# A change to a kernel

A Trainium2 kernel in Tile for eight cores. Each change is traced through the code before it is run; then its result is given, and at the end why.

## The inputs

From the reference program:

~~~python
kernel_name = 'mk_conv_preact_d2_conv_nhwc64_e7ce08'
_drawn_inputs = setup_float32
def setup_float32(seed: int = 0):
    np.random.seed(seed)
    _w = jnp.asarray
    def _rec_inputs():
        import jax
        import jax.numpy as jnp
        _gk = jax.random.key(0)
        x = -0.000125 + 0.9999 * jax.random.normal(jax.random.fold_in(_gk, 1), (8, 256, 256, 64), jnp.float32)
        return x
    x = _rec_inputs()
    def _L0_conv_setup():
        import jax, jax.numpy as jnp
        import numpy as np
        MODES = 12
        IN_C = 64
        OUT_C = 64
        key = jax.random.key(0)
        k1, k2, k3 = jax.random.split(key, 3)
        x = jax.random.normal(k1, (8, 256, 256, IN_C), dtype=jnp.float32)
        w_real = jax.random.normal(k2, (IN_C, OUT_C, MODES, MODES), dtype=jnp.float32) * 0.01
        w_imag = jax.random.normal(k3, (IN_C, OUT_C, MODES, MODES), dtype=jnp.float32) * 0.01
        return {'x': x, 'w_real': w_real, 'w_imag': w_imag}
    _L0_conv_all = _L0_conv_setup()
    _L0_conv_in = {k: v for k, v in _L0_conv_all.items() if k in ('w_real', 'w_imag', )}
    del _L0_conv_all
    def _L1_conv_setup():
        import jax, jax.numpy as jnp
        import numpy as np
        M0F, M0B, M1 = (16, 16, 17)
        key = jax.random.key(0)
        k1, k2, k3 = jax.random.split(key, 3)
        X = jax.random.normal(k1, (16, 128, 128, 64), dtype=jnp.float32)
        kernel_re = jax.random.uniform(k2, (32, 17, 64, 64), dtype=jnp.float32)
        kernel_im = jax.random.uniform(k3, (32, 17, 64, 64), dtype=jnp.float32)
        return {'X': X, 'kernel_re': kernel_re, 'kernel_im': kernel_im}
    _L1_conv_all = _L1_conv_setup()
    _L1_conv_in = {k: v for k, v in _L1_conv_all.items() if k in ('kernel_re', 'kernel_im', )}
    del _L1_conv_all
    return {
        "x": x,
        "L0_conv_w_real": _L0_conv_in["w_real"],
        "L0_conv_w_imag": _L0_conv_in["w_imag"],
        "L1_conv_kernel_re": _L1_conv_in["kernel_re"],
        "L1_conv_kernel_im": _L1_conv_in["kernel_im"],
    }
def setup_float32(seed=0):
    import zlib
    import numpy as np
    out = dict(_drawn_inputs(seed))
    spreads = {}
    factors = {'L0_conv_w_real': 4.281, 'L0_conv_w_imag': 4.268}
    for name, (base, spread) in spreads.items():
        noise = np.random.default_rng([zlib.crc32(name.encode()), seed]).standard_normal(out[name].shape)
        drawn = base * np.exp(spread * noise) if base else spread * noise
        out[name] = jnp.asarray(drawn.astype(out[name].dtype))
    for name, factor in factors.items():
        out[name] = (out[name] * factor).astype(out[name].dtype)
    return out
def setup_inputs():
    return {k: jnp.asarray(v).astype(jnp.bfloat16) for k, v in setup_float32(0).items()}
~~~

## The kernel

This version passes the check below.

~~~python
import ml_dtypes
import numpy as np
from concourse import bass, mybir
from concourse.libnrt import PhysicalAddress, get_dma_mask_from_physical, logical_to_physical_core_id
BF = mybir.dt.bfloat16
F32 = mybir.dt.float32
ALU = mybir.AluOpType
ACT = mybir.ActivationFunctionType
ET = mybir.EngineType
AX = mybir.AxisListType
N2 = 65536
GROUPS = [(0, 1), (2, 3, 4), (5, 6, 7)]
NG = len(GROUPS)
def input_shard_spec():
    return {"x": (None, None, ("core_a", "core_b", "hbm"), None)}
def _modes(s):
    if s == 0:
        return [0, 8, -16, -8], [("c", 0), ("s", 16), ("c", 8), ("s", 8), ("c", 16)]
    return [s, s + 8, -s, -(s + 8)], [("c", s), ("s", s), ("c", s + 8), ("s", s + 8), None]
def _hval(comp):
    h = np.arange(256)
    if comp is None:
        return np.zeros(256)
    t = 2 * np.pi * comp[1] * h / 256
    return np.cos(t) if comp[0] == "c" else np.sin(t)
def _offsets(cols):
    off, o = {}, 0
    for k, n in cols.items():
        off[k] = (o, o + n)
        o += n
    return off, o
_SIZES = sorted({len(g) for g in GROUPS})
_BF = {"hf": 80, "wfb": 136, "hi": 512, "idn": 128, "ones": 1}
_FF = {"pm": 64, "gm": 64, "f0": 1, "eps": 1}
for _n in _SIZES:
    _BF.update({f"cb{_n}": 32 * _n, f"wi{_n}": 32 * _n})
    _FF.update({f"selt{_n}": 2 * _n, f"cf{_n}": 24 * _n, f"cfz{_n}": 24 * _n, f"cz{_n}": 8 * _n,
                f"fd{_n}": 2 * _n, f"fx{_n}": 4 * _n, f"fz{_n}": 2 * _n, f"mask{_n}": 4 * _n})
def _tables():
    bo, bn = _offsets(_BF)
    fo, fn = _offsets(_FF)
    tb = np.zeros((8, 128, bn))
    tf = np.zeros((8, 128, fn), np.float32)
    hf = np.zeros((256, 8, 5))
    hi = np.zeros((8, 5, 256))
    for s in range(8):
        _, hc = _modes(s)
        for a in range(5):
            hf[:, s, a] = _hval(hc[a])
            hi[s, a] = _hval(hc[a])
    hf = hf.reshape(2, 128, 40).transpose(1, 0, 2).reshape(128, 80)
    hi = hi.reshape(40, 256)
    nn = np.arange(17)
    for s in range(8):
        ms, hc = _modes(s)
        def put(name, v):
            v = np.asarray(v).reshape(np.shape(v)[0], -1)
            tab, off = (tb, bo) if name in bo else (tf, fo)
            assert v.shape[1] == off[name][1] - off[name][0], name
            tab[s, : v.shape[0], off[name][0] : off[name][1]] = v
        w = 32 * s + np.arange(32)
        cs = np.stack([np.cos(2 * np.pi * np.outer(w, nn) / 256), np.sin(2 * np.pi * np.outer(w, nn) / 256)], -1)
        wfb = np.zeros((32, 4, 17, 2, 4))
        for c in range(4):
            wfb[:, c, :, :, c] = cs
        comb = np.zeros((2, 5, 4, 2))
        cf = np.zeros((4, 3, 2))
        for j, m in enumerate(ms):
            ac = hc.index(("c", abs(m)))
            sg = 1.0 if m >= 0 else -1.0
            comb[0, ac, j, 0] += 1
            comb[1, ac, j, 1] -= 1
            cf[j, 2 if ac == 4 else 0] = [1, -1]
            if m != 0:
                as_ = hc.index(("s", abs(m)))
                comb[0, as_, j, 1] -= sg
                comb[1, as_, j, 0] -= sg
                cf[j, 1] = [-sg, -sg]
        up_comb = np.stack([-comb[..., 1], comb[..., 0]], -1)
        lo, up = np.zeros((4, 2)), np.zeros((4, 2))
        for p in range(2):
            lo[p] = up[p] = 0.5
            lo[2 + p], up[2 + p] = [0.5, -0.5], [-0.5, 0.5]
        if s == 0:
            lo[0], up[0], lo[2], up[2] = [1, 0], [0, 1], 0, 0
        half = lambda a, b: np.concatenate([np.repeat(a.reshape(1, -1), 64, 0), np.repeat(b.reshape(1, -1), 64, 0)])
        f0 = 1.0 if s == 0 else 0.0
        g = np.kron(np.eye(32), np.ones((2, 2)))
        put("hf", hf)
        put("wfb", wfb.reshape(128, 136))
        hi2 = np.zeros((2, 40, 2, 256))
        for ch in range(2):
            hi2[ch, :, ch] = hi
        put("hi", hi2.reshape(80, 512))
        put("idn", np.eye(128))
        put("ones", np.ones((128, 1)))
        put("pm", np.concatenate([g, g]))
        put("gm", g)
        put("f0", np.full((128, 1), f0))
        put("eps", np.full((128, 1), 1e-5))
        for n in _SIZES:
            dup = lambda v: np.repeat(np.asarray(v, float)[..., None], n, -1)
            cb = np.zeros((n, 8, 5, 2, 2, 4, 2, n))
            wi = np.zeros((n, 17, 2, n, 32))
            for b in range(n):
                for hf_, c in enumerate((comb, up_comb)):
                    cb[b, :, :, hf_, :, :, :, b] = c.transpose(1, 0, 2, 3)[None]
                wi[b, :, :, b, :] = cs.transpose(1, 2, 0)
            put(f"cb{n}", cb.reshape(40 * n, 32 * n))
            put(f"wi{n}", wi.reshape(34 * n, 32 * n))
            put(f"selt{n}", np.tile(np.eye(2 * n), (8, 1)))
            put(f"cf{n}", half(dup(cf), dup(cf)) / 1.0)
            put(f"cfz{n}", half(dup(cf), dup(cf)) / N2)
            put(f"cz{n}", half(dup(lo), dup(up)) / 2)
            put(f"fd{n}", half(dup([f0, 0]), dup([0, f0])))
            put(f"fx{n}", -0.5 * half(dup([f0, 0, 0, f0]), dup([0, f0, -f0, 0])))
            put(f"fz{n}", half(dup([0.5 * f0 / N2, -0.5 * f0 / N2]), np.zeros(2 * n)))
            put(f"mask{n}", np.tile(dup([1.0, 1.0] + [1.0 if s < 4 else 0.0] * 2).reshape(1, -1), (128, 1)))
    return tb.astype(ml_dtypes.bfloat16), tf, bo, fo
def kernel(tc, ins, outs):
    nc = tc.nc
    x, out = ins["x"], outs[0]
    wre, wim = ins["L0_conv_w_real"], ins["L0_conv_w_imag"]
    kre, kim = ins["L1_conv_kernel_re"], ins["L1_conv_kernel_im"]
    tb_np, tf_np, bo, fo = _tables()
    tb_d = nc.inline_tensor(tb_np, name="tab_bf")
    tf_d = nc.inline_tensor(tf_np, name="tab_f")
    pid = nc.sync.partition_id()
    sync_dep = mybir.DependencyInfo(mybir.DependencyClass.Sync, mybir.DependencyReason.DATA)
    from contextlib import ExitStack
    with ExitStack() as es:
        P = lambda name, bufs=1, **kw: es.enter_context(tc.tile_pool(name=name, bufs=bufs, **kw))
        big = P("big")
        fw = P("fw", 2)
        fw1 = P("fw1")
        mx = P("mx", 2)
        ps = P("ps", 2, space=bass.MemoryType.PSUM)
        ps1 = P("ps1", 2, space=bass.MemoryType.PSUM)
        tb = big.tile([128, tb_np.shape[2]], BF, name="tb")
        tf = big.tile([128, tf_np.shape[2]], F32, name="tf")
        B = lambda k, p=128: tb[0:p, bo[k][0]:bo[k][1]]
        F = lambda k, p=128: tf[0:p, fo[k][0]:fo[k][1]]
        xt = [big.tile([128, 2, 2048], BF, name=f"xt{b}") for b in range(8)]
        slots = [big.tile([128, 2048], BF, name=f"slot{s}") for s in range(7)]
        cm = [big.tile([128, 2560], BF, name=f"cm{g}") for g in range(NG)]
        sr = [big.tile([16 * len(GROUPS[g]), 64], F32, name=f"sr{g}") for g in range(NG)]
        tr = [big.tile([16 * len(GROUPS[g]), 64], F32, name=f"tr{g}") for g in range(NG)]
        kt = big.tile([128, 4, 1152], BF, name="kt")
        ks = big.tile([128, 2, 2, 17, 64], BF, name="ks")
        w0r = big.tile([128, 2, 64, 12], BF, name="w0r")
        w0 = big.tile([128, 2, 12, 2, 64], BF, name="w0")
        cols = [big.tile([128, 2 * len(GROUPS[g])], F32, name=f"col{g}") for g in range(NG)]
        warm = big.tile([128, 1], F32, name="warm")
        issued = []
        def load(o, i, depth=3):
            d = nc.sync.dma_start(out=o, in_=i)
            if len(issued) >= depth:
                tc.add_manual_dep(d.ins, issued[-depth].ins.name, sync_dep, reason="bounded queue")
            issued.append(d)
        def load_x(b):
            for a in range(2):
                load(xt[b][:, a], x[b, a * 128:(a + 1) * 128].rearrange("h w c -> h (w c)"))
        def load_w():
            for p in range(2):
                for ri, w in enumerate((wre, wim)):
                    m = pid if p == 0 else (pid + 8) % 12
                    load(w0r[64 * ri:64 * ri + 64, p], w[:, :, bass.ds(m, 1), :].rearrange("c o m n -> c o (m n)"))
        def load_k():
            rows = {(0, 0): pid, (0, 1): 16 + (16 - pid) % 16, (1, 0): pid + 8, (1, 1): 24 - pid}
            for p in range(2):
                for pp in range(2):
                    for ri, k in enumerate((kre, kim)):
                        load(ks[64 * pp:64 * pp + 64, p, ri],
                             k[bass.ds(rows[p, pp], 1)].rearrange("x y i j -> (x y i) j").rearrange("(p k) j -> p k j", k=17))
        load(xt[0][:, 0], x[0, 0:128].rearrange("h w c -> h (w c)"))
        load(tb[:], tb_d[bass.ds(pid, 1)].rearrange("s p c -> (s p) c"))
        load(xt[0][:, 1], x[0, 128:256].rearrange("h w c -> h (w c)"))
        load(tf[:], tf_d[bass.ds(pid, 1)].rearrange("s p c -> (s p) c"))
        load_x(1)
        load_k()
        load_w()
        load_x(2)
        for b in range(3, 8):
            load_x(b)
        nc.scalar.activation(out=warm[:], in_=F("eps"), func=ACT.Sqrt)
        cc = es.enter_context(tc.collective(
            replica_groups=[list(range(8))], sems=3 * NG + 8,
            shared_outs=[t[:] for t in (*slots, *cm, *sr, *tr)]))
        sem_a, sem_t, sem_d = cc.sems[0:NG], cc.sems[NG:2 * NG], cc.sems[2 * NG:3 * NG]
        arr, credit = cc.sems[3 * NG:3 * NG + 7], cc.sems[3 * NG + 7]
        due = [0] * NG
        def prep_w():
            for p in range(2):
                (nc.scalar.copy if p == 0 else nc.vector.tensor_copy)(
                    out=w0[:, p], in_=w0r[:, p].rearrange("c o n -> c n o").unsqueeze(2).to_broadcast([128, 12, 2, 64]))
        def prep_k():
            for lo in range(0, 17, 4):
                hi = min(17, lo + 4)
                t = ps.tile([128, 4, 2, 128], BF, name="kps", tag="wf")
                for n in range(lo, hi):
                    for p in range(2):
                        for r in range(2):
                            nc.tensor.transpose(t[64 * r:64 * r + 64, n - lo, p, :], ks[:, p, r, n], B("idn"))
                for p in range(2):
                    o = kt[:, p::2, 0:1088].rearrange("k h (q n) -> k n h q", n=17)[:, lo:hi]
                    i = t[:, 0:hi - lo, p].rearrange("k n (h q) -> k n h q", h=2)
                    if p == 0:
                        nc.scalar.activation(out=o, in_=i, func=ACT.Copy, scale=2.0 / N2)
                    else:
                        nc.vector.tensor_scalar(out=o, in0=i, scalar1=2.0 / N2, scalar2=None, op0=ALU.mult)
        class Forward:
            def __init__(self, g, i):
                self.g, self.i, self.nb, self.xb = g, i, len(GROUPS[g]), xt[GROUPS[g][i]]
            def hdft(self, a):
                if a == 0:
                    self.fp = [ps.tile([128, 8, 40], F32, name="fps", tag="f1") for _ in range(2)]
                for cg in range(16):
                    nc.tensor.matmul(self.fp[cg // 8][:, cg % 8], lhsT=self.xb[:, a, cg:2048:16],
                                     rhs=B("hf")[:, 40 * a:40 * a + 40], start=a == 0 and cg % 8 == 0, stop=a == 1,
                                     skip_group_check=True)
            def hcopy(self):
                self.f1 = fw.tile([128, 16, 40], BF, name="f1")
                nc.vector.tensor_copy(out=self.f1[:, 0:8], in_=self.fp[0][:])
                nc.scalar.copy(out=self.f1[:, 8:16], in_=self.fp[1][:])
                self.ms = fw.tile([40, 34, 64], BF, name="ms")
            def wdft(self, lo, hi):
                for t in range(lo, hi):
                    q0, n = 3 * t, min(3, 16 - 3 * t)
                    wp = ps.tile([40, 3, 34, 4], F32, name="wps", tag="wf")
                    for q in range(n):
                        nc.tensor.matmul(wp[:, q].rearrange("s n c -> s (n c)"), lhsT=self.f1[:, q0 + q], rhs=B("wfb"),
                                         start=True, stop=True)
                    o = self.ms[:].rearrange("s n (c q) -> s q n c", c=4)[:, q0:q0 + n]
                    (nc.vector.tensor_copy if t % 2 else nc.scalar.copy)(out=o, in_=wp[:, 0:n])
            def send(self):
                due[self.g] += cc.remote_dma_broadcast_einops(
                    cm[self.g][40 * self.i:40 * self.i + 40, 0:2176], self.ms[:].rearrange("s n c -> s (n c)"),
                    remote_sem=sem_a[self.g], rearrange="R (S a) f -> S (R a) f", sizes={"a": 5})
            def square(self, a, eng):
                if a == 0:
                    self.sq = [None, None]
                sq = self.sq[a] = fw.tile([128, 2048], BF, name=f"sq{a}")
                if eng is nc.scalar:
                    nc.scalar.activation(out=sq[:], in_=self.xb[:, a], func=ACT.Square)
                else:
                    eng.tensor_mul(out=sq[:], in0=self.xb[:, a], in1=self.xb[:, a])
            def sums(self, a, sq):
                if a == 0 and not sq:
                    self.sps = ps1.tile([128, 512], F32, name="sps", tag="sums")
                src = self.sq[a] if sq else self.xb[:, a]
                c = 0 if sq else 1
                for q in range(16):
                    nc.tensor.matmul(self.sps[:, c:c + 1], lhsT=src[:, 128 * q:128 * q + 128], rhs=B("ones"),
                                     start=a == 0 and not sq and q == 0, stop=a == 1 and q == 15, skip_group_check=True)
            def col(self):
                nc.vector.tensor_copy(out=cols[self.g][:, self.i::self.nb], in_=self.sps[:, 0:2])
            def spectrum(self):
                self.hdft(0)
                self.hdft(1)
                self.hcopy()
                self.wdft(0, 6)
                self.send()
            def power(self):
                self.square(0, nc.scalar)
                self.square(1, nc.vector)
                for sq in (0, 1):
                    for a in range(2):
                        self.sums(a, sq)
                self.col()
        def stats(g):
            nb = len(GROUPS[g])
            sp2 = ps1.tile([128, 512], F32, name="sp2", tag="sums")
            nc.tensor.matmul(sp2[0:2 * nb, 0:64], lhsT=cols[g][:], rhs=F("pm"), start=True, stop=True)
            ss = mx.tile([2 * nb, 64], F32, name=f"ss{nb}", tag="ss")
            nc.vector.tensor_copy(out=ss[:], in_=sp2[0:2 * nb, 0:64])
            due[g] += cc.remote_dma_broadcast_einops(sr[g][:], ss[:], remote_sem=sem_a[g], repeat="R b f -> S (R b) f")
        def norm(nb, sxx, sx):
            msq = mx.tile([128, nb], F32, name=f"msq{nb}", tag="msq")
            nc.vector.scalar_tensor_tensor(out=msq[:], in0=sx, scalar=(0.5 / N2) ** 2, in1=sx, op0=ALU.mult, op1=ALU.mult)
            var = mx.tile([128, nb], F32, name=f"var{nb}", tag="var")
            nc.vector.scalar_tensor_tensor(out=var[:], in0=sxx, scalar=0.5 / N2, in1=msq[:], op0=ALU.mult, op1=ALU.subtract)
            sd = mx.tile([128, nb], F32, name=f"sd{nb}", tag="sd")
            nc.scalar.activation(out=sd[:], in_=var[:], func=ACT.Sqrt, bias=F("eps"))
            rs = mx.tile([128, nb], F32, name=f"rs{nb}", tag="rs")
            nc.vector.reciprocal(out=rs[:], in_=sd[:])
            return rs
        halves = [slice(0, 64), slice(64, 128)]
        keep = {}
        def change(g, nb, T, zv, xv):
            t1 = T([64, 12, 2, 2, nb], F32, "t1")
            nc.vector.scalar_tensor_tensor(out=t1[:].rearrange("k n p r b -> k n (p r b)"),
                                           in0=zv[0:64].rearrange("k n p r b -> k n (p r b)"), scalar=0.25,
                                           in1=xv[0:64, 0:12, 0:2].rearrange("k n p r b -> k n (p r b)"), op0=ALU.mult, op1=ALU.add)
            pr = T([64, 50, nb], F32, "pr")
            nc.vector.scalar_tensor_tensor(out=pr[:, 0:48], in0=zv[0:64].rearrange("k n p r b -> k (n p r) b"),
                                           scalar=2.0 / N2, in1=t1[:].rearrange("k n p r b -> k (n p r) b"),
                                           op0=ALU.mult, op1=ALU.mult)
            nc.vector.tensor_mul(out=pr[:, 48:50], in0=zv[0:64, 0, 0], in1=F(f"fz{nb}", 64).rearrange("k (r b) -> k r b", r=2))
            nc.vector.tensor_mul(out=pr[:, 48:50], in0=pr[:, 48:50], in1=zv[0:64, 0, 0])
            t2 = T([64, 2 * nb], F32, "t2")
            nc.vector.tensor_reduce(out=t2[:, 0:nb], in_=pr[:].rearrange("k e b -> k b e"), axis=AX.X, op=ALU.add)
            nc.vector.tensor_scalar(out=t2[:, nb:2 * nb], in0=zv[0:64, 0, 0, 0], scalar1=F("f0", 64), scalar2=None, op0=ALU.mult)
            tp = ps.tile([128, 512], F32, name="tp", tag="mix")
            nc.tensor.matmul(tp[0:2 * nb, 0:64], lhsT=t2[:], rhs=F("gm", 64), start=True, stop=True)
            tsd = T([2 * nb, 64], F32, "tsd")
            nc.vector.tensor_copy(out=tsd[:], in_=tp[0:2 * nb, 0:64])
            inc = cc.remote_dma_broadcast_einops(tr[g][:], tsd[:], remote_sem=sem_t[g], repeat="R k f -> S (R k) f")
            keep[g] = (inc,)
        def mix_a(g):
            nb = len(GROUPS[g])
            T = lambda shape, dt, name: mx.tile(shape, dt, name=f"{name}{nb}", tag=name)
            cc.wait_inc(sem_a[g], due[g], acquire=[cm[g][:], sr[g][:]])
            rv = cm[g][0:40 * nb, 0:2176].rearrange("k (n u c) -> k n u c", n=17, u=2)
            xp = ps.tile([128, 17, 4, 2, nb], F32, name="xp", tag="mix")
            w = 8 * nb
            for n in range(17):
                for u in range(2):
                    for i, h in enumerate(halves):
                        nc.tensor.matmul(xp[h, n].rearrange("k j r b -> k (j r b)"), lhsT=rv[:, n, u],
                                         rhs=B(f"cb{nb}", 40 * nb)[:, w * (2 * i + u):w * (2 * i + u) + w], start=u == 0, stop=u == 1)
            stp = ps.tile([128, 512], F32, name="stp", tag="mix")
            for h in halves:
                nc.tensor.matmul(stp[h, 0:2 * nb], lhsT=sr[g][:], rhs=F(f"selt{nb}", 16 * nb), start=True, stop=True)
            xh = T([128, 12, 2, 2, 2, nb], BF, "xh")
            nc.scalar.copy(out=xh[:, :, :, 0].rearrange("k n p r b -> k n p (r b)"),
                           in_=xp[:, 0:12, 0:2].rearrange("k n p r b -> k n p (r b)"))
            nc.vector.tensor_scalar(out=xh[:, :, :, 1, 0], in0=xp[:, 0:12, 0:2, 1], scalar1=-1.0, scalar2=None, op0=ALU.mult)
            nc.vector.tensor_copy(out=xh[:, :, :, 1, 1], in_=xp[:, 0:12, 0:2, 0])
            xv = T([128, 17, 4, 2, nb], F32, "xv")
            nc.scalar.copy(out=xv[:], in_=xp[:])
            st = T([128, 2 * nb], F32, "st")
            nc.vector.tensor_copy(out=st[:], in_=stp[:, 0:2 * nb])
            dc = T([128, 2, 2, nb], F32, "dc")
            nc.vector.tensor_mul(out=dc[:].rearrange("k i r b -> k (i r) b"), in0=F(f"fx{nb}").rearrange("k (e b) -> k e b", e=4),
                                 in1=st[:, nb:2 * nb].unsqueeze(1).to_broadcast([128, 4, nb]))
            nc.vector.tensor_add(out=xh[:, 0, 0, 0], in0=dc[:, 0], in1=xp[:, 0, 0])
            nc.vector.tensor_sub(out=xh[:, 0, 0, 1, 0], in0=dc[:, 1, 0], in1=xp[:, 0, 0, 1])
            nc.vector.tensor_add(out=xh[:, 0, 0, 1, 1], in0=dc[:, 1, 1], in1=xp[:, 0, 0, 0])
            zp = ps.tile([128, 12, 2, 2, 2 * nb], F32, name="zp", tag="mix")
            for n in list(range(1, 12)) + [0]:
                for p in (1, 0):
                    nc.tensor.matmul(zp[:, n, p].rearrange("k i e -> k (i e)"), lhsT=w0[:, p, n].rearrange("k d o -> k (d o)"),
                                     rhs=xh[:, n, p].rearrange("k i r b -> k (i r b)"), start=True, stop=True)
            rs = norm(nb, st[:, 0:nb], st[:, nb:2 * nb])
            rm = T([128, 2, 2 * nb], F32, "rm")
            nc.vector.tensor_mul(out=rm[:].rearrange("k p (r b) -> k (p r) b", r=2), in0=F(f"mask{nb}").rearrange("k (e b) -> k e b", e=4),
                                 in1=rs[:].unsqueeze(1).to_broadcast([128, 4, nb]))
            zv = T([128, 12, 2, 2, nb], F32, "zv")
            for i, h in enumerate(halves):
                nc.vector.tensor_mul(out=zv[h].rearrange("k n p r b -> k n p (r b)"), in0=zp[h, :, :, i],
                                     in1=rm[h].unsqueeze(1).to_broadcast([64, 12, 2, 2 * nb]))
                if i == 0:
                    change(g, nb, T, zv, xv)
            keep[g] += (st, xv, zv)
        def mix_x(g):
            nb = len(GROUPS[g])
            T = lambda shape, dt, name: mx.tile(shape, dt, name=f"{name}{nb}", tag=name)
            inc, st, xv, zv = keep[g]
            nc.vector.scalar_tensor_tensor(out=xv[:, 1:12, 0:2].rearrange("k n p r b -> k n (p r b)"),
                                           in0=zv[:, 1:12].rearrange("k n p r b -> k n (p r b)"), scalar=0.5,
                                           in1=xv[:, 1:12, 0:2].rearrange("k n p r b -> k n (p r b)"), op0=ALU.mult, op1=ALU.add)
            z0 = T([128, 2, 4 * nb], F32, "z0")
            nc.vector.tensor_mul(out=z0[:], in0=zv[:, 0].rearrange("k p r b -> k (p r b)").unsqueeze(1).to_broadcast([128, 2, 4 * nb]),
                                 in1=F(f"cz{nb}").rearrange("k (q e) -> k q e", q=2))
            x0 = xv[:, 0].rearrange("k j r b -> k (j r b)")
            nc.vector.scalar_tensor_tensor(out=x0, in0=x0, scalar=0.5, in1=z0[:].rearrange("k q e -> k (q e)"),
                                           op0=ALU.mult, op1=ALU.add)
            zd = T([64, 12, 2, 2, 2 * nb], BF, "zd")
            for p in range(2):
                nc.vector.tensor_mul(
                    out=zd[:, :, p], in0=zv[0:64, :, p].rearrange("k n r b -> k n (r b)").unsqueeze(2).to_broadcast([64, 12, 2, 2 * nb]),
                    in1=F(f"cfz{nb}", 64).rearrange("k (j t e) -> k j t e", j=4, t=3)[:, p, 0:2].unsqueeze(1).to_broadcast([64, 12, 2, 2 * nb]))
            keep[g] = st, xv, zd, inc
        def mix_b(g):
            nb = len(GROUPS[g])
            T = lambda shape, dt, name: mx.tile(shape, dt, name=f"{name}{nb}", tag=name)
            st, xv, zd, inc = keep[g]
            cc.wait_inc(sem_t[g], inc, acquire=[tr[g][:]])
            tq = ps.tile([128, 512], F32, name="tq", tag="mix")
            for h in halves:
                nc.tensor.matmul(tq[h, 0:2 * nb], lhsT=tr[g][:], rhs=F(f"selt{nb}", 16 * nb), start=True, stop=True)
            s1 = T([128, 2 * nb], F32, "s1")
            nc.vector.tensor_add(out=s1[:], in0=tq[:, 0:2 * nb], in1=st[:])
            rs1 = norm(nb, s1[:, 0:nb], s1[:, nb:2 * nb])
            dc1 = T([128, 2, nb], F32, "dc1")
            nc.vector.tensor_mul(out=dc1[:], in0=F(f"fd{nb}").rearrange("k (r b) -> k r b", r=2),
                                 in1=s1[:, nb:2 * nb].unsqueeze(1).to_broadcast([128, 2, nb]))
            nc.vector.scalar_tensor_tensor(out=xv[:, 0, 0], in0=dc1[:], scalar=-0.25, in1=xv[:, 0, 0], op0=ALU.mult, op1=ALU.add)
            cfr = T([128, 4, 3, 2 * nb], F32, "cfr")
            nc.vector.tensor_mul(out=cfr[:].rearrange("k j t (r b) -> k (j t r) b", b=nb),
                                 in0=F(f"cf{nb}").rearrange("k (q b) -> k q b", b=nb),
                                 in1=rs1[:].unsqueeze(1).to_broadcast([128, 24, nb]))
            xw = T([128, 4, 17, 3, 2 * nb], BF, "xw")
            for j in (2, 0, 1, 3):
                nt = 3 if j == 2 else 2
                nc.vector.tensor_mul(out=xw[:, j, :, 0:nt],
                                     in0=xv[:, :, j].rearrange("k n r b -> k n (r b)").unsqueeze(2).to_broadcast([128, 17, nt, 2 * nb]),
                                     in1=cfr[:, j, 0:nt].unsqueeze(1).to_broadcast([128, 17, nt, 2 * nb]))
            yq = ps.tile([128, 17, 5, 2 * nb], F32, name="yp", tag="mix")
            yp = yq[0:64]
            for j in (2, 0, 1, 3):
                nt = 3 if j == 2 else 2
                t0 = 3 * (j % 2)
                for n in range(17):
                    nc.tensor.matmul(yq[:, n, t0:t0 + nt].rearrange("k t e -> k (t e)"), lhsT=kt[:, j, 64 * n:64 * n + 128],
                                     rhs=xw[:, j, n, 0:nt].rearrange("k t e -> k (t e)"), start=n == 0 and j == 2, stop=False,
                                     skip_group_check=True)
                if j < 2:
                    nc.tensor.matmul(yp[:, 0:12, t0:t0 + 2], lhsT=B("idn")[0:64, 0:64],
                                     rhs=zd[:, :, j], start=False, stop=True, skip_group_check=True)
            db = T([64, 5, nb, 17, 2], BF, "db")
            ev = [nc.scalar.copy, nc.vector.tensor_copy]
            for p in range(2):
                v = yp.rearrange("k n t (r b) -> k t b n r", b=nb)
                ev[p](out=db[:, 2 * p], in_=v[:, 3 * p])
                for u in range(2):
                    ev[p](out=db[:, 2 * p + 1, :, :, u], in_=v[:, 3 * p + 1, :, :, 1 - u])
                if p == 0:
                    ev[1](out=db[:, 4], in_=v[:, 2])
            dp = ps.tile([34 * nb, 5, 64], F32, name="dp", tag="mix")
            for a in range(5):
                nc.tensor.matmul(dp[:, a], lhsT=db[:, a].rearrange("k b n u -> k (b n u)"), rhs=B("idn")[0:64, 0:64],
                                 start=True, stop=True)
            ds = T([34 * nb, 5, 64], BF, "ds")
            nc.vector.tensor_copy(out=ds[:], in_=dp[:])
            keep[g] = cc.remote_dma_broadcast_einops(cm[g][0:34 * nb, :].rearrange("k (R f) -> k R f", R=8),
                                                     ds[:].rearrange("k a c -> k (a c)"),
                                                     remote_sem=sem_d[g], repeat="R p f -> S p R f")
        def winverse(g):
            nb = len(GROUPS[g])
            cc.wait_inc(sem_d[g], keep[g], acquire=[cm[g][:]])
            dr = cm[g][0:34 * nb, :].rearrange("k (e d c) -> k c d e", e=40, d=2)
            dm = fw1.tile([34 * nb, 32, 2, 40], BF, name="dm")
            bt = keep[g] = fw1.tile([80, nb, 32, 32], BF, name=f"bt{nb}", tag="bt")
            m = 8 if nb <= 2 else 4
            ev = [nc.vector.tensor_copy, nc.scalar.copy]
            for q in range(4):
                ev[q % 2](out=dm[:, 8 * q:8 * q + 8], in_=dr[:, 8 * q:8 * q + 8])
            for q in range(32 // m):
                bp = ps.tile([80, m, nb, 32], F32, name="bps", tag="wf")
                for c in range(m):
                    nc.tensor.matmul(bp[:, c].rearrange("k b w -> k (b w)"), lhsT=dm[:, m * q + c].rearrange("k d e -> k (d e)"),
                                     rhs=B(f"wi{nb}", 34 * nb), start=True, stop=True)
                ev[q % 2](out=bt[:, :, :, m * q:m * q + m].rearrange("k b w c -> k c b w"), in_=bp[:])
        def hinverse(g, i):
            bt, xb = keep[g], xt[GROUPS[g][i]]
            for a in range(2):
                for ch in range(2):
                    for wh in range(2):
                        op = ps.tile([128, 16, 32], F32, name="ops", tag="f1")
                        sl = xb[:, a].rearrange("h (w c) -> h w c", c=64)[:, 16 * wh:16 * wh + 16, 32 * ch:32 * ch + 32]
                        h0 = 256 * ch + 128 * a
                        nc.tensor.matmul(op[:], lhsT=B("hi", 80)[:, h0:h0 + 128], rhs=bt[:, i, 16 * wh:16 * wh + 16],
                                         start=True, stop=wh == 0)
                        if wh:
                            nc.tensor.matmul(op[:], lhsT=B("idn"), rhs=sl, start=False, stop=True)
                            nc.scalar.copy(out=sl, in_=op[:])
                        else:
                            nc.vector.tensor_add(out=sl, in0=op[:], in1=sl)
        def outv(r, k):
            b, a = divmod(k, 2)
            return out[b, a * 128:(a + 1) * 128, 32 * r:32 * r + 32, :].rearrange("h w c -> h (w c)")
        def rounds(k0, k1):
            for arm in tc.SwitchCoreId([ET.Pool, ET.SP], n=512):
                rank = arm.logical % 8
                base = (arm.logical - rank) % 128
                phys = lambda r: logical_to_physical_core_id(base + r, arm.node_id_4, trn_type="TRN2")
                me = arm.pa.phys % 128
                stores = []
                def store(r, k, src):
                    d = nc.sync.dma_start(out=outv(r, k), in_=src)
                    if len(stores) >= 3:
                        tc.add_manual_dep(d.ins, stores[-3].ins.name, sync_dep, reason="bounded queue")
                    stores.append(d)
                for k in range(k0, k1):
                    b, a = divmod(k, 2)
                    if rank == 0:
                        if k > 0:
                            for s in range(1, 8):
                                pa = PhysicalAddress.from_phys(phys(s))
                                m = get_dma_mask_from_physical(me, phys(s))
                                cc.remote_sem_update(credit, pid=pa.pnc, routing_id=pa.rid, dma_engine_mask=m & -m,
                                                     release=[slots[s - 1][:]])
                        store(0, k, xt[b][:, a])
                        for s in range(1, 8):
                            m = get_dma_mask_from_physical(phys(s), me)
                            cc.wait_inc(arr[s - 1], bin(m).count("1"), acquire=[slots[s - 1][:]])
                            store(s, k, slots[s - 1][:])
                    else:
                        pa = PhysicalAddress.from_phys(phys(0))
                        if k > 0:
                            cc.wait_inc(credit, 1, block_collective=True)
                        cc.remote_dma(slots[rank - 1][:], xt[b][:, a], remote_sem=arr[rank - 1], pid=pa.pnc,
                                      routing_id=pa.rid, dma_engine_mask=get_dma_mask_from_physical(me, phys(0)))
        es.enter_context(tc.manual_schedule(engines={ET.PE, ET.Activation, ET.DVE, ET.Pool, ET.SP}))
        fa, fb = Forward(0, 0), Forward(0, 1)
        nc.vector.memset(kt[:, :, 1088:1152], 0.0)
        fa.hdft(0)
        fa.square(0, nc.scalar)
        fa.sums(0, 0)
        fa.sums(0, 1)
        fa.hdft(1)
        fa.square(1, nc.vector)
        fa.hcopy()
        fa.sums(1, 0)
        fa.sums(1, 1)
        fa.wdft(0, 2)
        fb.square(0, nc.gpsimd)
        fb.hdft(0)
        fa.wdft(2, 4)
        fb.hdft(1)
        fb.hcopy()
        fa.wdft(4, 6)
        fa.col()
        fa.send()
        fb.square(1, nc.gpsimd)
        fb.wdft(0, 6)
        fb.send()
        fb.sums(0, 0)
        fb.sums(1, 0)
        fb.sums(0, 1)
        fb.sums(1, 1)
        fb.col()
        stats(0)
        prep_k()
        prep_w()
        mix_a(0)
        mix_x(0)
        f2, f3, f4 = (Forward(1, i) for i in range(3))
        f5, f6, f7 = (Forward(2, i) for i in range(3))
        f2.hdft(0)
        f2.hdft(1)
        mix_b(0)
        f2.hcopy()
        f2.wdft(0, 6)
        f2.send()
        winverse(0)
        hinverse(0, 0)
        rounds(0, 1)
        hinverse(0, 1)
        f3.spectrum()
        rounds(1, 2)
        f2.power()
        f4.spectrum()
        f3.power()
        f4.power()
        stats(1)
        mix_a(1)
        mix_x(1)
        rounds(2, 3)
        f5.spectrum()
        mix_b(1)
        f5.power()
        rounds(3, 4)
        f6.spectrum()
        winverse(1)
        for i in range(3):
            hinverse(1, i)
        rounds(4, 5)
        f7.spectrum()
        rounds(5, 6)
        f6.power()
        f7.power()
        stats(2)
        mix_a(2)
        mix_x(2)
        rounds(6, 7)
        mix_b(2)
        rounds(7, 8)
        winverse(2)
        for i in range(3):
            hinverse(2, i)
        rounds(8, 16)
~~~

## The check

Each version is built for the chip and then run in the instruction-level simulator with its race detector on. The run must end, and the outputs must be finite and agree with the reference within bounds. A version can fail by a data race, a semaphore race, a deadlock, NaN or inf, wrong values, a read of memory that it has not written, or a refusal by the build. The simulator fills memory that was never written with NaN and refuses most reads of bytes that still belong to an earlier tile. Tile gives a tile its slot at its first write; tiles of one tag take their slots in the order in which the code first writes them, while other ready work may be reordered; a deadlock over slots is found when the kernel is built.

## Change 1, to the kernel above

~~~diff
--- before.py
+++ after.py
@@ -133,7 +133,7 @@
         big = P("big")
         fw = P("fw", 2)
         fw1 = P("fw1")
-        mx = P("mx", 2)
+        mx = P("mx", 1)
         ps = P("ps", 2, space=bass.MemoryType.PSUM)
         ps1 = P("ps1", 2, space=bass.MemoryType.PSUM)
         tb = big.tile([128, tb_np.shape[2]], BF, name="tb")
@@ -141,58 +141,52 @@
         B = lambda k, p=128: tb[0:p, bo[k][0]:bo[k][1]]
         F = lambda k, p=128: tf[0:p, fo[k][0]:fo[k][1]]
         xt = [big.tile([128, 2, 2048], BF, name=f"xt{b}") for b in range(8)]
-        slots = [big.tile([128, 2048], BF, name=f"slot{s}") for s in range(7)]
+        slots = [[big.tile([128, 2048], BF, name=f"slot{d}_{s}") for s in range(7)] for d in range(2)]
         cm = [big.tile([128, 2560], BF, name=f"cm{g}") for g in range(NG)]
         sr = [big.tile([16 * len(GROUPS[g]), 64], F32, name=f"sr{g}") for g in range(NG)]
         tr = [big.tile([16 * len(GROUPS[g]), 64], F32, name=f"tr{g}") for g in range(NG)]
         kt = big.tile([128, 4, 1152], BF, name="kt")
-        ks = big.tile([128, 2, 2, 17, 64], BF, name="ks")
-        w0r = big.tile([128, 2, 64, 12], BF, name="w0r")
+        ks = [[slots[1][2 * p + r][:, 0:1088].rearrange("k (n j) -> k n j", n=17) for r in range(2)] for p in range(2)]
+        w0r = [slots[1][4 + p][:, 0:768].rearrange("k (o n) -> k o n", n=12) for p in range(2)]
         w0 = big.tile([128, 2, 12, 2, 64], BF, name="w0")
         cols = [big.tile([128, 2 * len(GROUPS[g])], F32, name=f"col{g}") for g in range(NG)]
         warm = big.tile([128, 1], F32, name="warm")
         issued = []
-        def load(o, i, depth=3):
+        def load(o, i, depth=3, after=None):
             d = nc.sync.dma_start(out=o, in_=i)
             if len(issued) >= depth:
                 tc.add_manual_dep(d.ins, issued[-depth].ins.name, sync_dep, reason="bounded queue")
+            if after is not None:
+                tc.add_manual_dep(d.ins, after.ins.name, sync_dep, reason="exchange first")
             issued.append(d)
-        def load_x(b):
-            for a in range(2):
-                load(xt[b][:, a], x[b, a * 128:(a + 1) * 128].rearrange("h w c -> h (w c)"))
-        def load_w():
+        def load_x(b, halves=(0, 1), **kw):
+            for a in halves:
+                load(xt[b][:, a], x[b, a * 128:(a + 1) * 128].rearrange("h w c -> h (w c)"), **kw)
+        def load_w(**kw):
             for p in range(2):
                 for ri, w in enumerate((wre, wim)):
                     m = pid if p == 0 else (pid + 8) % 12
-                    load(w0r[64 * ri:64 * ri + 64, p], w[:, :, bass.ds(m, 1), :].rearrange("c o m n -> c o (m n)"))
-        def load_k():
+                    load(w0r[p][64 * ri:64 * ri + 64], w[:, :, bass.ds(m, 1), :].rearrange("c o m n -> c o (m n)"), **kw)
+        def load_k(**kw):
             rows = {(0, 0): pid, (0, 1): 16 + (16 - pid) % 16, (1, 0): pid + 8, (1, 1): 24 - pid}
             for p in range(2):
                 for pp in range(2):
                     for ri, k in enumerate((kre, kim)):
-                        load(ks[64 * pp:64 * pp + 64, p, ri],
-                             k[bass.ds(rows[p, pp], 1)].rearrange("x y i j -> (x y i) j").rearrange("(p k) j -> p k j", k=17))
-        load(xt[0][:, 0], x[0, 0:128].rearrange("h w c -> h (w c)"))
-        load(tb[:], tb_d[bass.ds(pid, 1)].rearrange("s p c -> (s p) c"))
-        load(xt[0][:, 1], x[0, 128:256].rearrange("h w c -> h (w c)"))
-        load(tf[:], tf_d[bass.ds(pid, 1)].rearrange("s p c -> (s p) c"))
-        load_x(1)
-        load_k()
-        load_w()
-        load_x(2)
-        for b in range(3, 8):
-            load_x(b)
-        nc.scalar.activation(out=warm[:], in_=F("eps"), func=ACT.Sqrt)
+                        load(ks[p][ri][64 * pp:64 * pp + 64],
+                             k[bass.ds(rows[p, pp], 1)].rearrange("x y i j -> (x y i) j").rearrange("(p k) j -> p k j", k=17), **kw)
+        nc.vector.memset(warm[:], 1.0)
+        nc.scalar.activation(out=warm[:], in_=warm[:], func=ACT.Sqrt)
         cc = es.enter_context(tc.collective(
-            replica_groups=[list(range(8))], sems=3 * NG + 8,
-            shared_outs=[t[:] for t in (*slots, *cm, *sr, *tr)]))
+            replica_groups=[list(range(8))], sems=3 * NG + 16,
+            shared_outs=[t[:] for t in (*slots[0], *slots[1], *cm, *sr, *tr)]))
         sem_a, sem_t, sem_d = cc.sems[0:NG], cc.sems[NG:2 * NG], cc.sems[2 * NG:3 * NG]
-        arr, credit = cc.sems[3 * NG:3 * NG + 7], cc.sems[3 * NG + 7]
+        arr = [cc.sems[3 * NG + 8 * d:3 * NG + 8 * d + 7] for d in range(2)]
+        credit = [cc.sems[3 * NG + 8 * d + 7] for d in range(2)]
         due = [0] * NG
         def prep_w():
             for p in range(2):
                 (nc.scalar.copy if p == 0 else nc.vector.tensor_copy)(
-                    out=w0[:, p], in_=w0r[:, p].rearrange("c o n -> c n o").unsqueeze(2).to_broadcast([128, 12, 2, 64]))
+                    out=w0[:, p], in_=w0r[p].rearrange("c o n -> c n o").unsqueeze(2).to_broadcast([128, 12, 2, 64]))
         def prep_k():
             for lo in range(0, 17, 4):
                 hi = min(17, lo + 4)
@@ -200,7 +194,7 @@
                 for n in range(lo, hi):
                     for p in range(2):
                         for r in range(2):
-                            nc.tensor.transpose(t[64 * r:64 * r + 64, n - lo, p, :], ks[:, p, r, n], B("idn"))
+                            nc.tensor.transpose(t[64 * r:64 * r + 64, n - lo, p, :], ks[p][r][:, n], B("idn"))
                 for p in range(2):
                     o = kt[:, p::2, 0:1088].rearrange("k h (q n) -> k n h q", n=17)[:, lo:hi]
                     i = t[:, 0:hi - lo, p].rearrange("k n (h q) -> k n h q", h=2)
@@ -223,15 +217,15 @@
                 nc.vector.tensor_copy(out=self.f1[:, 0:8], in_=self.fp[0][:])
                 nc.scalar.copy(out=self.f1[:, 8:16], in_=self.fp[1][:])
                 self.ms = fw.tile([40, 34, 64], BF, name="ms")
-            def wdft(self, lo, hi):
+            def wdft(self, lo, hi, tags=("wf",)):
                 for t in range(lo, hi):
                     q0, n = 3 * t, min(3, 16 - 3 * t)
-                    wp = ps.tile([40, 3, 34, 4], F32, name="wps", tag="wf")
+                    wp = ps.tile([40, 3, 34, 4], F32, name="wps", tag=tags[t % len(tags)])
                     for q in range(n):
                         nc.tensor.matmul(wp[:, q].rearrange("s n c -> s (n c)"), lhsT=self.f1[:, q0 + q], rhs=B("wfb"),
                                          start=True, stop=True)
                     o = self.ms[:].rearrange("s n (c q) -> s q n c", c=4)[:, q0:q0 + n]
-                    (nc.vector.tensor_copy if t % 2 else nc.scalar.copy)(out=o, in_=wp[:, 0:n])
+                    self.last = (nc.vector.tensor_copy if t % 2 else nc.scalar.copy)(out=o, in_=wp[:, 0:n])
             def send(self):
                 due[self.g] += cc.remote_dma_broadcast_einops(
                     cm[self.g][40 * self.i:40 * self.i + 40, 0:2176], self.ms[:].rearrange("s n c -> s (n c)"),
@@ -285,7 +279,7 @@
             nc.vector.reciprocal(out=rs[:], in_=sd[:])
             return rs
         halves = [slice(0, 64), slice(64, 128)]
-        keep = {}
+        keep, marks = {}, {}
         def change(g, nb, T, zv, xv):
             t1 = T([64, 12, 2, 2, nb], F32, "t1")
             nc.vector.scalar_tensor_tensor(out=t1[:].rearrange("k n p r b -> k n (p r b)"),
@@ -303,7 +297,7 @@
             tp = ps.tile([128, 512], F32, name="tp", tag="mix")
             nc.tensor.matmul(tp[0:2 * nb, 0:64], lhsT=t2[:], rhs=F("gm", 64), start=True, stop=True)
             tsd = T([2 * nb, 64], F32, "tsd")
-            nc.vector.tensor_copy(out=tsd[:], in_=tp[0:2 * nb, 0:64])
+            marks["t", g] = nc.vector.tensor_copy(out=tsd[:], in_=tp[0:2 * nb, 0:64])
             inc = cc.remote_dma_broadcast_einops(tr[g][:], tsd[:], remote_sem=sem_t[g], repeat="R k f -> S (R k) f")
             keep[g] = (inc,)
         def mix_a(g):
@@ -422,7 +416,7 @@
                 nc.tensor.matmul(dp[:, a], lhsT=db[:, a].rearrange("k b n u -> k (b n u)"), rhs=B("idn")[0:64, 0:64],
                                  start=True, stop=True)
             ds = T([34 * nb, 5, 64], BF, "ds")
-            nc.vector.tensor_copy(out=ds[:], in_=dp[:])
+            marks["d", g] = nc.vector.tensor_copy(out=ds[:], in_=dp[:])
             keep[g] = cc.remote_dma_broadcast_einops(cm[g][0:34 * nb, :].rearrange("k (R f) -> k R f", R=8),
                                                      ds[:].rearrange("k a c -> k (a c)"),
                                                      remote_sem=sem_d[g], repeat="R p f -> S p R f")
@@ -437,7 +431,7 @@
             for q in range(4):
                 ev[q % 2](out=dm[:, 8 * q:8 * q + 8], in_=dr[:, 8 * q:8 * q + 8])
             for q in range(32 // m):
-                bp = ps.tile([80, m, nb, 32], F32, name="bps", tag="wf")
+                bp = ps.tile([80, m, nb, 32], F32, name="bps", tag=("wf", "mix")[q // 2 % 2])
                 for c in range(m):
                     nc.tensor.matmul(bp[:, c].rearrange("k b w -> k (b w)"), lhsT=dm[:, m * q + c].rearrange("k d e -> k (d e)"),
                                      rhs=B(f"wi{nb}", 34 * nb), start=True, stop=True)
@@ -445,18 +439,18 @@
         def hinverse(g, i):
             bt, xb = keep[g], xt[GROUPS[g][i]]
             for a in range(2):
-                for ch in range(2):
-                    for wh in range(2):
-                        op = ps.tile([128, 16, 32], F32, name="ops", tag="f1")
-                        sl = xb[:, a].rearrange("h (w c) -> h w c", c=64)[:, 16 * wh:16 * wh + 16, 32 * ch:32 * ch + 32]
-                        h0 = 256 * ch + 128 * a
-                        nc.tensor.matmul(op[:], lhsT=B("hi", 80)[:, h0:h0 + 128], rhs=bt[:, i, 16 * wh:16 * wh + 16],
-                                         start=True, stop=wh == 0)
-                        if wh:
-                            nc.tensor.matmul(op[:], lhsT=B("idn"), rhs=sl, start=False, stop=True)
-                            nc.scalar.copy(out=sl, in_=op[:])
-                        else:
-                            nc.vector.tensor_add(out=sl, in0=op[:], in1=sl)
+                for q in range(4):
+                    ch, wh = divmod(q, 2)
+                    op = ps.tile([128, 16, 32], F32, name="ops", tag=("f1", "wf")[q % 2])
+                    sl = xb[:, a].rearrange("h (w c) -> h w c", c=64)[:, 16 * wh:16 * wh + 16, 32 * ch:32 * ch + 32]
+                    h0 = 256 * ch + 128 * a
+                    nc.tensor.matmul(op[:], lhsT=B("hi", 80)[:, h0:h0 + 128], rhs=bt[:, i, 16 * wh:16 * wh + 16],
+                                     start=True, stop=q != 1)
+                    if q == 1:
+                        nc.tensor.matmul(op[:], lhsT=B("idn"), rhs=sl, start=False, stop=True)
+                        nc.scalar.copy(out=sl, in_=op[:])
+                    else:
+                        nc.vector.tensor_add(out=sl, in0=op[:], in1=sl)
         def outv(r, k):
             b, a = divmod(k, 2)
             return out[b, a * 128:(a + 1) * 128, 32 * r:32 * r + 32, :].rearrange("h w c -> h (w c)")
@@ -475,25 +469,33 @@
                 for k in range(k0, k1):
                     b, a = divmod(k, 2)
                     if rank == 0:
-                        if k > 0:
+                        d = (k + 1) % 2
+                        if k + 1 < 16:
                             for s in range(1, 8):
                                 pa = PhysicalAddress.from_phys(phys(s))
                                 m = get_dma_mask_from_physical(me, phys(s))
-                                cc.remote_sem_update(credit, pid=pa.pnc, routing_id=pa.rid, dma_engine_mask=m & -m,
-                                                     release=[slots[s - 1][:]])
+                                cc.remote_sem_update(credit[d], pid=pa.pnc, routing_id=pa.rid, dma_engine_mask=m & -m,
+                                                     release=[slots[d][s - 1][:]])
                         store(0, k, xt[b][:, a])
                         for s in range(1, 8):
                             m = get_dma_mask_from_physical(phys(s), me)
-                            cc.wait_inc(arr[s - 1], bin(m).count("1"), acquire=[slots[s - 1][:]])
-                            store(s, k, slots[s - 1][:])
+                            sl = slots[k % 2][s - 1]
+                            cc.wait_inc(arr[k % 2][s - 1], bin(m).count("1"), acquire=[sl[:]])
+                            store(s, k, sl[:])
                     else:
                         pa = PhysicalAddress.from_phys(phys(0))
                         if k > 0:
-                            cc.wait_inc(credit, 1, block_collective=True)
-                        cc.remote_dma(slots[rank - 1][:], xt[b][:, a], remote_sem=arr[rank - 1], pid=pa.pnc,
+                            cc.wait_inc(credit[k % 2], 1, block_collective=True)
+                        cc.remote_dma(slots[k % 2][rank - 1][:], xt[b][:, a], remote_sem=arr[k % 2][rank - 1], pid=pa.pnc,
                                       routing_id=pa.rid, dma_engine_mask=get_dma_mask_from_physical(me, phys(0)))
         es.enter_context(tc.manual_schedule(engines={ET.PE, ET.Activation, ET.DVE, ET.Pool, ET.SP}))
         fa, fb = Forward(0, 0), Forward(0, 1)
+        load_x(0, (0,), depth=8)
+        load(tb[:], tb_d[bass.ds(pid, 1)].rearrange("s p c -> (s p) c"), depth=8)
+        load_x(0, (1,), depth=8)
+        load(tf[:], tf_d[bass.ds(pid, 1)].rearrange("s p c -> (s p) c"), depth=8)
+        load_x(1, depth=8)
+        load_w(depth=8)
         nc.vector.memset(kt[:, :, 1088:1152], 0.0)
         fa.hdft(0)
         fa.square(0, nc.scalar)
@@ -505,69 +507,78 @@
         fa.sums(1, 0)
         fa.sums(1, 1)
         fa.wdft(0, 2)
-        fb.square(0, nc.gpsimd)
         fb.hdft(0)
         fa.wdft(2, 4)
+        fb.square(0, nc.scalar)
         fb.hdft(1)
+        fb.square(1, nc.gpsimd)
         fb.hcopy()
         fa.wdft(4, 6)
         fa.col()
         fa.send()
-        fb.square(1, nc.gpsimd)
-        fb.wdft(0, 6)
+        fb.wdft(0, 6, ("wf", "mix"))
         fb.send()
+        load_k(after=fb.last)
         fb.sums(0, 0)
         fb.sums(1, 0)
         fb.sums(0, 1)
         fb.sums(1, 1)
         fb.col()
         stats(0)
-        prep_k()
         prep_w()
-        mix_a(0)
-        mix_x(0)
         f2, f3, f4 = (Forward(1, i) for i in range(3))
         f5, f6, f7 = (Forward(2, i) for i in range(3))
+        load_x(2, (0,))
+        mix_a(0)
+        load_x(2, (1,), after=marks["t", 0])
+        load_x(3)
+        prep_k()
+        mix_x(0)
+        mix_b(0)
+        load_x(4, after=marks["d", 0])
+        for b in (5, 6, 7):
+            load_x(b)
         f2.hdft(0)
         f2.hdft(1)
-        mix_b(0)
         f2.hcopy()
-        f2.wdft(0, 6)
-        f2.send()
         winverse(0)
         hinverse(0, 0)
         rounds(0, 1)
         hinverse(0, 1)
+        rounds(1, 2)
+        f2.wdft(0, 6)
+        f2.send()
         f3.spectrum()
-        rounds(1, 2)
         f2.power()
         f4.spectrum()
         f3.power()
         f4.power()
         stats(1)
+        rounds(2, 3)
         mix_a(1)
         mix_x(1)
-        rounds(2, 3)
         f5.spectrum()
+        rounds(3, 4)
         mix_b(1)
         f5.power()
-        rounds(3, 4)
+        winverse(1)
+        hinverse(1, 0)
+        rounds(4, 5)
+        hinverse(1, 1)
+        hinverse(1, 2)
         f6.spectrum()
-        winverse(1)
-        for i in range(3):
-            hinverse(1, i)
-        rounds(4, 5)
+        rounds(5, 6)
         f7.spectrum()
-        rounds(5, 6)
         f6.power()
         f7.power()
         stats(2)
+        rounds(6, 7)
         mix_a(2)
         mix_x(2)
-        rounds(6, 7)
+        rounds(7, 8)
         mix_b(2)
-        rounds(7, 8)
+        rounds(8, 9)
         winverse(2)
         for i in range(3):
             hinverse(2, i)
-        rounds(8, 16)
+        rounds(9, 16)
~~~

### Trace

1. The diff, hunk by hunk.
 - `mx` goes from 2 buffers to 1.
 - `slots` becomes two banks of seven tiles. `ks` and `w0r` become views of `slots[1]`.
 - `load` gains `after`. The early loads leave the top; `warm` is seeded by a memset.
 - Collective semaphores go from `3 * NG + 8` to `3 * NG + 16`. `arr` and `credit` are doubled.
 - `prep_w` and `prep_k` use the new views. `wdft` takes PSUM tags and records `last`; `marks` holds two copies.
 - `winverse` uses tags `wf` and `mix`; `hinverse` uses `f1` and `wf`, with the identity matmul only at q=1.
 - `rounds` alternates banks and grants credit one round ahead.
 - The schedule is reordered, with loads inside it.

2. SBUF space, in bytes per partition, each tile rounded up to 32.
 - `big`: `xt` 65536, `slots` 14·4096 = 57344, `cm` 15360, `sr` and `tr` 1536, `kt` 9216, `w0` 6144, `tb` 1177·2 = 2354 → 2368, `tf` 480·4 = 1920, `cols` 96, `warm` 32. Sum 159552.
 - `fw`: 2·(1280 + 4352 + 4096 + 4096) = 27648. `fw1`: 5120 + 6144 = 11264.
 - `mx` at nb=3: ss 256, msq/var/sd/rs 128, t1 576, pr 608, t2 32, tsd 256, xh 576, xv 1632, st 32, dc 64, rm 64, zv 576, z0 96, zd 576, s1 32, dc1 32, cfr 288, xw 2464, db 1024, ds 640. Sum 9952.
 - Total 208416. The Trainium skill's SBUF page gives about 208 KiB usable, which is 212992. It fits, with about 4400 spare.

3. PSUM space. Tags `f1`, `wf`, `mix` with two buffers each take six banks, and `sums` takes two: eight. The largest re-tagged tile is `bps` at nb=2, 8·2·32·4 = 2048 bytes, one bank. `wps` is 1632.

4. Does one `mx` buffer make a slot wait on itself? `st` and `xv` live from `mix_a(g)` to `mix_b(g)`, `zv` from `mix_a(g)` to `mix_x(g)`, and `zd` from `mix_x(g)` to `mix_b(g)`. The order is `mix_a(0)`, `mix_b(0)`, `stats(1)`, `mix_a(1)`, `mix_b(1)`, `stats(2)`, `mix_a(2)`. No two groups overlap. Within a group, `norm` runs twice: the first `rs` is last read by `rm`, before the second is written in `mix_b`. `tsd` and `ds` of the next group wait only for the previous group's sends. Nothing here can cycle.

5. Can the PSUM tags lock PE? It is enough that each tile's evacuation precedes the next claim of its slot in program order. `f2.hdft` takes both `f1` banks and `f2.hcopy` empties them before `hinverse(0, 0)`. In `mix_a`, xp and stp take the `mix` pair, and both are read out in program order before zp and tp claim theirs. `dp` is copied to `ds` before `winverse` claims `mix`. In `fb.wdft`, t=0,2,4 use `wf` and t=1,3,5 use `mix`, each copied out at once, before `mix_a`. No later claim is needed for an earlier release.

6. Who writes `ks` and `w0r`? `load_w` fills `w0r[p]` as `slots[1][4]` and `[5]`, columns 0:768, partitions 0:64 and 64:128, from [64, 64, 12]. `load_k` fills `slots[1][0..3]`, columns 0:1088, from [64, 17, 64]. `prep_w` and `prep_k` follow in the code, on the same tiles, so the reads are tracked. `ks[p][r][:, n]` is [128, 64], as the old slice. `prep_k` precedes `mix_b(0)`, the first reader of `kt`; `prep_w` precedes `mix_a(0)`.

7. Could a remote write land in `slots[1]` while weights still lie there? Only rank 0's slots receive remote data. A peer's first write there is round 1, which needs `cc.wait_inc(credit[k % 2], 1, ...)`, i.e. `credit[1]`. Rank 0 sends it in round 0, with d=1, under `release=[slots[d][s - 1][:]]`, after the weight loads and the prep reads of those bytes. Round 0's uncredited write goes to `slots[0]`, which has no local use before it. The release closes this for s=1..7.

8. Credit counts. Rank 0 grants at k=0..14, that is 15 grants; a peer waits at k=1..15, 15 waits. Round 0 grants bank 1, round 1 bank 0, round 14 bank 1 for round 15. Can two `credit[1]` increments meet one wait? The second, in round 2, releases `slots[1][s - 1]` after its round 1 store, which follows the wait on `arr[1][s - 1]`. That arrival comes from the peer's send after its first credit wait. The chain is closed, likewise for `arr`: round k+2's send needs a credit issued after round k's wait. Indices run 9..16 and 17..24 of 25.

9. Are sent halves ready? Round 0 sends `xt[0]` half 0 after `hinverse(0, 0)`, round 1 half 1. Rounds 2 and 3 send `xt[1]` after `hinverse(0, 1)`. Round 4 sends `xt[2]` after `hinverse(1, 0)`; rounds 6 to 9 send `xt[3]` and `xt[4]` after `hinverse(1, 2)`. Rounds 10..15 follow `hinverse(2, i)`.

10. Can SP lock on the new `after` edges? `load_k(after=fb.last)` waits for the t=5 copy, which needs x0, x1 and the tables, all issued before. The second half of x2 waits for `marks["t", 0]`, set in `mix_a(0)`; that needs `w0` from `load_w` and peers' spectra, all sent earlier. `load_x(4)` waits for `marks["d", 0]`, which needs `kt` from `load_k` and the `sem_t` exchange. Nothing on these paths needs x2 or later. All loads precede `rounds(0, 1)`, and all ranks share one order, so a message's send precedes its wait.

11. `hinverse` arithmetic. q=0..3 gives (ch, wh) = (0,0), (0,1), (1,0), (1,1). q=1 stops on the identity matmul; the others add the residual on DVE with one PSUM and one SBUF input, which is legal. `bt` is rewritten by `winverse(1)` after `hinverse(0, 1)` reads it. GpSimd squares only SBUF tiles. `warm` is written before it is read.

12. Ordering of `xt` reads: `fb.square(0, nc.scalar)` and the sums finish before `hinverse` overwrites, through tracked accesses to the same tile.

13. No fault was found. The riskiest new access is a peer's round 1 write into rank 0's `slots[1]`, where weights lay; the round 0 grant with `release=[slots[d][s - 1][:]]` closes it. What remains is how the builder treats local writes to a shared output and the space margin of about 4400 bytes. A pass is expected.

Verdict before the run: it passes the check (chance of passing: 79 in 100).

### Result

The version passed the check.

## Why change 1 passed

A near version read memory that it had not written, or went out of bounds:

~~~text
concourse.bass_interp.WorkerFailure: Worker process crashed during simulation: 1 (exit code 1), 2 (exit code 1), 3 (exit code 1), 4 (exit code 1), 5 (exit code 1), 6 (exit code 1), 8 (exit code 1)
Worker 1 raised RuntimeError: Attempt to read data for sbuf tensor tf_115 (id: 7) accessed memory that's uninitialized
(The other workers' errors are in this exception's `raised`, and on stderr.)
~~~

From that version to this one:

~~~diff
--- before.py
+++ after.py
@@ -175,5 +175,6 @@
                         load(ks[p][ri][64 * pp:64 * pp + 64],
                              k[bass.ds(rows[p, pp], 1)].rearrange("x y i j -> (x y i) j").rearrange("(p k) j -> p k j", k=17), **kw)
-        nc.scalar.activation(out=warm[:], in_=F("eps"), func=ACT.Sqrt)
+        nc.vector.memset(warm[:], 1.0)
+        nc.scalar.activation(out=warm[:], in_=warm[:], func=ACT.Sqrt)
         cc = es.enter_context(tc.collective(
             replica_groups=[list(range(8))], sems=3 * NG + 16,
~~~

The easiest place to break was the early `activation` that warms the Sqrt table. Change 1 moves every load, `load(tf[:], ...)` included, below `tc.manual_schedule`, while the warm-up stays above it. In the near version that instruction still had `in_=F("eps")`, a slice of `tf`, so the code read `tf` before any line had written it. Tile's own dependency for this read could only point to an earlier write, so nothing made the read wait for the later load. The worker's message fits: a read of `tf_115` "accessed memory that's uninitialized".

The version that passed differs in those lines alone: `nc.vector.memset(warm[:], 1.0)` writes `warm`, then the activation reads `warm` and no table. The rule, a read such as this one, of a tile that only local loads fill, needs an earlier write in the code, rests on the message and the check's text.

The reuse of `slots[1]` for weights also holds. A peer's first send into it sits behind `cc.wait_inc(credit[k % 2], 1, block_collective=True)`, which really runs as a Pool wait and holds that peer's later sends; rank 0 grants it under `release=[slots[d][s - 1][:]]`, after the weights were read.

On a chip. No chip run of this version is shown, and a pass in the simulator leaves that open.

The trace in hindsight. The forecast was right. Step 11 decided the near version's fault, in one line: "`warm` is written before it is read"; steps 7 and 8 closed the credit chain. Step 2 holds on a recount: the widths are 857 + 64·(2 + 3) = 1177 for `tb` and 130 + 70·(2 + 3) = 480 for `tf`, so 2368 bytes padded and 1920 bytes. The `big` sum is 159552 and the total 208416, leaving about 4400 bytes. The pass settles step 13's doubts about local writes to a shared output and about space.

To carry over. When loads move below instructions that stood after them, check each instruction left above for operands that those loads filled, table slices used only for warm-up included.
